# Conditioned transformer block: self and cross attention, feed-forward, routed experts

A Trainium2 kernel in raw Bass, and a series of changes to it. Each change is traced through the code, then its result is given.

The function `plan` builds one list of steps, and each engine's block walks that list and performs its own part of every step, ordered across engines by named semaphores. Attention runs in 40 rounds of four heads: PE writes scores into the three banks of `ST`, ACT applies Exp into `PT`, PE accumulates the values in `UP`, and ACT's `gather` copies `UP` to `U` once per pair of units, eight times in all. Row maxima pass through the banks of `S`, and transposes and projections take turns in `MB`. The same eight PSUM banks serve the feed-forward, context, router and expert steps through `bank(b, i)`, where `b` 0 names `ST` and `UP` and `b` 1 names `S` and `MB`. A write to a reused bank is held by a PE wait on the semaphore that the bank's last reader raises, or on one raised after that read.

## The inputs

The reference program's inputs, by name, type and shape:

~~~text
x: float32 [2, 512, 128]
ctx_1024: float32 [2, 77, 128]
cond_1024: float32 [2, 128]
L0_xcond_ln1_g: float32 [128]
L0_xcond_ln1_b: float32 [128]
L0_xcond_aff1_w: float32 [128, 256]
L0_xcond_aff1_b: float32 [256]
L0_xcond_ln2_g: float32 [128]
L0_xcond_ln2_b: float32 [128]
L0_xcond_aff2_w: float32 [128, 256]
L0_xcond_aff2_b: float32 [256]
L0_xcond_sa_qw: float32 [128, 128]
L0_xcond_sa_qb: float32 [128]
L0_xcond_sa_kw: float32 [128, 128]
L0_xcond_sa_kb: float32 [128]
L0_xcond_sa_vw: float32 [128, 128]
L0_xcond_sa_vb: float32 [128]
L0_xcond_sa_ow: float32 [128, 128]
L0_xcond_sa_ob: float32 [128]
L0_xcond_ca_qw: float32 [128, 128]
L0_xcond_ca_qb: float32 [128]
L0_xcond_ca_kw: float32 [128, 128]
L0_xcond_ca_kb: float32 [128]
L0_xcond_ca_vw: float32 [128, 128]
L0_xcond_ca_vb: float32 [128]
L0_xcond_ca_ow: float32 [128, 128]
L0_xcond_ca_ob: float32 [128]
L0_xcond_ffn_w1: float32 [128, 512]
L0_xcond_ffn_b1: float32 [512]
L0_xcond_ffn_w2: float32 [512, 128]
L0_xcond_ffn_b2: float32 [128]
L1_xcond_ln_gamma: float32 [128]
L1_xcond_ln_beta: float32 [128]
L1_xcond_Wq: float32 [128, 128]
L1_xcond_Wk: float32 [128, 128]
L1_xcond_Wv: float32 [128, 128]
L1_xcond_router_W: float32 [384, 3]
L1_xcond_router_b: float32 [3]
L1_xcond_e_w1: float32 [3, 384, 256]
L1_xcond_e_b1: float32 [3, 256]
L1_xcond_e_w2: float32 [3, 256, 128]
L1_xcond_e_b2: float32 [3, 128]
L1_xcond_gate_w1: float32 [384, 128]
L1_xcond_gate_b1: float32 [128]
L1_xcond_gate_w2: float32 [128, 128]
L1_xcond_gate_b2: float32 [128]
L1_xcond_out_w: float32 [128, 128]
L1_xcond_out_b: float32 [128]
~~~

## The kernel

This version passes the check below. Parts that the changes do not touch are left out, as marked.

~~~python
from contextlib import ExitStack
import concourse.bass as bass
from concourse import mybir
F32 = mybir.dt.float32
BF16 = mybir.dt.bfloat16
ALU = mybir.AluOpType
ACT = mybir.ActivationFunctionType
AX = mybir.AxisListType
B, L, D = 2, 512, 128
H, DH = 16, 8
LC = 77
DFF = 512
P = 128
QT = L // P
E, RH = 3, 256
RC = RH // P
NE = E * RC + 1
NF = DFF // P
EPS = 1e-5
SCALE = 1.0 / (DH ** 0.5)
SCALE1 = D ** -0.5
HEADS = 4
GROUPS = H // HEADS
PARTS = 3
Q_RUNS = [(0, 3), (1, 2), (2, 1)]
K_RUNS = [(None, 3), (None, 2), (None, 1)]
STACK_DMAS = 16 * 3
STRIP_DMAS = 16 * 2
DIRECT_DMAS = 16 * 6
STACK = 6 * DH
STRIP = 64
VECTORS = [("ln1_g", 1), ("ln1_b", 1), ("aff1_b", 2), ("ln2_g", 1), ("ln2_b", 1), ("aff2_b", 2),
# ... lines 33 to 36 left out
EARLY = [("vec", sum(n for _, n in VECTORS)), ("aff1_w", 2 * D), ("sa_qw", D), ("sa_kw", D),
         ("sa_vw", D)]
LATE = [("ctxT", B * LC), ("ca_kw", D), ("ca_vw", D), ("Wk", D), ("WqT", D), ("Wv", D),
        ("sa_ow", D), ("ca_qw", D), ("ca_ow", D), ("aff2_w", 2 * D), ("ffn_w1", DFF),
        ("ffn_w2", DFF), ("router_W", 3 * E), ("e_w1", 3 * E * RH), ("e_w2", E * RC * D),
        ("gate_w1", 3 * D), ("gate_w2", D), ("out_w", D)]
def places(fields):
    at, out = 0, {}
    for name, n in fields:
        out[name] = at
        at += n
    return out, at
VEC_AT, _ = places(VECTORS)
EARLY_AT, EARLY_N = places(EARLY)
LATE_AT, LATE_N = places(LATE)
SELF, CROSS = 0, 1
TWO_ONES = 1 + 0x3F80 / 2 ** 23
EVENTS = (4 * QT, 4)
WARM = 8
ROUND = ("M", 0, 1, "M", "V", "M", 2, "M", 3)
WITH_V = ROUND.index("V")
END = len(ROUND) - 1
HIDDEN_RING = (3, 6)
RING = 2 * GROUPS
def plan():
    steps = []
    pairs = [[(kind, b, g) for g in range(2 * r, 2 * r + 2)]
             for kind, b, r in ((SELF, 0, 0), (SELF, 0, 1), (SELF, 1, 0), (CROSS, 0, 0), (CROSS, 0, 1),
                                (SELF, 1, 1), (CROSS, 1, 0), (CROSS, 1, 1))]
    units = [unit for pair in pairs for unit in pair]
    rounds = [(u, kt) for u in units for kt in range(QT if u[0] == SELF else 1)]
    first_round = {u: n for n, (u, kt) in enumerate(rounds) if kt == 0}
    reached = {u for u in units if u[0] == SELF}
    todo = {u: list(range(EVENTS[u[0]])) for u in units}
    due = {}
    def maxima(n=1):
        for _ in range(n):
            ready = sorted((u for u in reached if todo[u]), key=lambda u: (u[0] == SELF, units.index(u)))
            if ready:
                u = ready[0]
                steps.append(("maxima", u, todo[u].pop(0)))
                if not todo[u]:
                    steps.append(("split",) + u)
    def put(n, place, *what):
        due.setdefault((n, place), []).extend(what)
    maxima(EVENTS[SELF])
    steps.append(("mrows",) + units[0])
    for _ in range(WARM):
        maxima()
        steps.append(("warm", 2))
    for n, (unit, kt) in enumerate(rounds):
        kind, b, g = unit
        if unit == (CROSS, 1, 0):
            due.clear()
            steps += [("values",) + rounds[n - 1] + (n - 1,), ("gather", SELF, 1, 1)]
            steps += [("ffn1", 0, 0), ("natural", SELF, 1, 1), ("normalise", SELF, 1, 1), ("ffn1", 0, 1)]
            steps += [("turn", SELF, 1), ("ffn1", 0, 2), ("project", SELF, 1), ("residual", SELF, 1)]
            steps += [("ffn1", 0, 3), ("queries", 1), ("rests", 1), ("strips", 1)]
            steps += [("ffn2", 0, c) for c in range(NF)]
            steps += [("norm", 1, 0), ("warm", 6), ("norm_back", 1, 0), ("context", 0)]
            reached |= {u for u in units if u[:2] == (CROSS, 1)}
            maxima(EVENTS[CROSS])
            steps += [("context_probs", 0)]
            maxima(EVENTS[CROSS])
            steps += [("mrows", CROSS, 1, 0), ("context_value", 0)]
            maxima(EVENTS[CROSS])
            steps += [("mrows", CROSS, 1, 1), ("router", 0)]
            maxima(EVENTS[CROSS])
            steps += [("mrows", CROSS, 1, 2), ("router_probs", 0), ("mrows", CROSS, 1, 3), ("warm", 14)]
        if kt == (QT if kind == SELF else 1) - 1 and g % 2 == 1:
            r = g // 2
            put(n + 1, WITH_V + 1, ("gather", kind, b, r))
            if (kind, r) == (SELF, 1):
                put(n + 1, END, ("natural", kind, b, r))
                put(n + 2, 0, ("normalise", kind, b, r))
                put(n + 2, WITH_V - 1, ("turn", kind, b))
                put(n + 2, END, ("project", kind, b))
                put(n + 3, 0, ("residual", kind, b))
                put(n + 3, 3, ("queries", b))
                put(n + 3, WITH_V + 1, ("rests", b))
                put(n + 3, WITH_V + 2, ("strips", b))
                put(n + 6, 4, ("reach", b))
            else:
                put(n + 2, 3, ("natural", kind, b, r))
                put(n + 2, WITH_V, ("normalise", kind, b, r))
            if (kind, r) == (CROSS, 1):
                put(n + 2, END, ("turn", kind, b))
                put(n + 3, 3, ("project", kind, b))
                put(n + 3, WITH_V, ("residual", kind, b))
                put(n + 4, 0, ("norm", 0, b))
                put(n + 5, END, ("norm_back", 0, b))
        ahead = rounds[n + 2][0] if n + 2 < len(rounds) else unit
        if n + 2 < len(rounds) and rounds[n + 2][1] == 0 and ahead[0] + ahead[1] < 2:
            put(n, END if ahead[0] == CROSS else WITH_V + 1, ("mrows",) + ahead)
        if CROSS in (kind, ahead[0]) and not (kind == CROSS and b == 1):
            put(n, 2, ("warm", 1))
            put(n, WITH_V + 1, ("warm", 1))
        for place, token in enumerate(ROUND):
            for step in due.pop((n, place), []):
                if step[0] == "reach":
                    reached |= {u for u in units if u[:2] == (CROSS, step[1])}
                else:
                    steps.append(step)
            if token == "M":
                maxima()
            elif token == "V" and n and unit != (CROSS, 1, 0):
                steps.append(("values",) + rounds[n - 1] + (n - 1,))
            elif token == "V":
                if n == 0:
                    steps.append(("warm", 4))
            else:
                steps.append(("scores", unit, kt, n, token))
                steps.append(("exps", unit, kt, n, token))
    steps += [("values",) + rounds[-1] + (len(rounds) - 1,), ("gather", CROSS, 1, 1)]
    steps += hidden(0, 0, 1) + [("natural", CROSS, 1, 1), ("normalise", CROSS, 1, 1)]
    steps += hidden(0, 1, 2) + [("turn", CROSS, 1)] + hidden(0, 2, 3)
    steps += [("project", CROSS, 1), ("residual", CROSS, 1)] + hidden(0, 3, 4) + [("norm", 0, 1)]
    steps += hidden(0, 4, 6) + [("norm_back", 0, 1)] + hidden(0, 6, NE)
    steps += [("ffn1", 1, c) for c in range(NF)] + [("spread", 0)]
    steps += [("ffn2", 1, c) for c in range(NF)] + [("norm", 1, 1)]
    steps += [("combine", 0, c) for c in range(4)] + [("norm_back", 1, 1)]
    steps += [("combine", 0, c) for c in range(4, E * RC)] + [("context", 1), ("routed", 0), ("out", 0)]
    steps += [("hidden_x", 1, c) for c in range(3)] + [("context_probs", 1)]
    steps += [("hidden_x", 1, 3), ("context_value", 1), ("hidden_x", 1, 4), ("hidden_x", 1, 5)]
    steps += [("hidden_ev", 1, 0), ("router", 1)] + [("hidden_ev", 1, c) for c in range(1, 4)]
    steps += [("router_probs", 1), ("hidden_ev", 1, 4), ("hidden_ev", 1, 5)] + hidden(1, 6, NE)
    steps += [("spread", 1)] + [("combine", 1, c) for c in range(E * RC)] + [("routed", 1), ("out", 1)]
    return steps
def hidden(b, first, end):
    return [(half, b, c) for c in range(first, end) for half in ("hidden_x", "hidden_ev")]
def counts(steps):
    seen, out = {}, []
    for s in steps:
        k = s[0]
        out.append(seen.get(k, 0))
        seen[k] = out[-1] + 1
    return out
def block_program(nc, x_nat, x_T, early, late, router_b, e_b2, out_T):
    steps = plan()
    nth = counts(steps)
    TURNS = {"mrows": "mT_out", "natural": "o_out", "turn": "oT_out", "project": "x_out",
             "queries": "rest_qx", "norm": "n_normed", "norm_back": "nT_out0"}
    bank_reader, before = [], None
    for st, n in zip(steps, nth):
        turn = st[0] in TURNS and (not st[0].startswith("norm") or st[1:] == (0, 0)) and st[0] != "normalise"
        bank_reader.append((turn, before))
        if turn:
            before = (TURNS[st[0]], n + 1)
    event_at, ev = {}, 0
    for s in steps:
        if s[0] == "maxima":
            event_at[s[1:]] = ev
            ev += 1
    norm_nth = {s[1:]: nth[i] for i, s in enumerate(steps) if s[0] == "norm"}
    fill_nth = {s[1:]: nth[i] for i, s in enumerate(steps) if s[0] == "gather"}
    turn_nth = {s[1:]: nth[i] for i, s in enumerate(steps) if s[0] == "turn"}
    normalise_nth = {s[1:]: nth[i] for i, s in enumerate(steps) if s[0] == "normalise"}
    residual_nth = {s[1:]: nth[i] for i, s in enumerate(steps) if s[0] == "residual"}
    ROUNDS = sum(s[0] == "scores" for s in steps) // HEADS
    CROSS_1 = ROUNDS - GROUPS
    split_nth = {s[1:]: nth[i] for i, s in enumerate(steps) if s[0] == "split"}
    mrows_nth = {s[1:]: nth[i] for i, s in enumerate(steps) if s[0] == "mrows"}
    queries_nth = {s[1]: nth[i] for i, s in enumerate(steps) if s[0] == "queries"}
    with ExitStack() as ctx:
        def sb(name, shape, dt=F32):
            return ctx.enter_context(nc.sbuf_tensor(name, shape, dt))
        def psum(name, shape, dt=F32):
            return ctx.enter_context(nc.psum_tensor(name, shape, dt))
        def sem(name):
            return ctx.enter_context(nc.semaphore(name))
# ... lines 207 to 225 left out
        QS = sb("QS", [P, B, H // 2, L], BF16)
        KS = sb("KS", [P, B, H // 2, L], BF16)
        QX = sb("QX", [P, B, H // 2, L], BF16)
        KX = sb("KX", [P, H // 2, B * LC], BF16)
# ... lines 230 to 233 left out
        VS = sb("VS", [P, B * QT, H, 32])
        VX = sb("VX", [LC, B, H, 32])
        PT = sb("PT", [P, 2, HEADS, L])
        negm = sb("negm", [P, RING, QT, 2, 2])
        mrest = sb("mrest", [P, RING, QT, 2, 2])
        mpart = sb("mpart", [P, RING, QT, 2, PARTS, 2], BF16)
        mT = sb("mT", [PARTS * HEADS, 2, L], BF16)
        U = sb("U", [P, 2, L])
        rden = sb("rden", [P, 2, QT, 8])
        O = sb("O", [P, B, QT, D])
        OT = sb("OT", [P, L])
# ... lines 245 to 266 left out
        S = psum("S", [P, 3, 512])
        ST = psum("ST", [P, 3, 512])
        UP = psum("UP", [P, 512])
        MB = psum("MB", [P, 512])
        MB16 = MB[:, :].bitcast(BF16)
        def bank(b, i):
            return [ST[:, 0, :], ST[:, 1, :], ST[:, 2, :], UP[:, :],
                    S[:, 0, :], S[:, 1, :], S[:, 2, :], MB[:, :]][4 * b + i]
        def norm_bank(site, b, i):
            return MB[:, :] if (site, b) == (0, 0) else bank(b, i)
        def hidden_bank(b, c):
            if b == 0:
                return bank(0, c % HIDDEN_RING[0])
            return [bank(0, 2), bank(0, 3), bank(0, 0), bank(0, 1), bank(1, 0), bank(1, 1)][c % HIDDEN_RING[1]]
        scr_q = nc.dram_tensor("scr_q", [B, 6, P, L], BF16, kind="Internal").ap()
        scr_k = nc.dram_tensor("scr_k", [B, 6, P, L], BF16, kind="Internal").ap()
        scr_kx = nc.dram_tensor("scr_kx", [6, P, B * LC], BF16, kind="Internal").ap()
        def ve(name, i=0, n=1):
            at = EARLY_AT["vec"] + VEC_AT[name] + i
            return w_early[:, at:at + n]
        def we(name, i=0, n=D):
            at = EARLY_AT[name] + i * D
            return w_early[:, at:at + n]
        def wl(name, i=0, n=D):
            at = LATE_AT[name] + i * D
            return w_late[:, at:at + n]
        names = """ld_x ld_early ld_xT ld_late ld_small consts ones_set zeros_set
# ... lines 294 to 298 left out
            s_ready max_out negm_out mp1 mp2 mparts mrows_ready mT_out mrows_in0 mrows_in1
            st_ready exp_out u_ready u_out nat_ready rden_out o_out turn_ready oT_out
            proj_ready x_out qx_ready qx1_out rest_qx qx2_out qx3_out
            n_ready n_stats n_aggr n_var n_rstd n_normed nT_ready nT_out0 nT_out1
            f_ready f_out f2_ready x3_out l_s_ready l_max l_sub l_exp l_sum l_rec l_p l_pT l_pT_out
            l_ev l_ev_out r_ready r_lg r_mx r_sub r_exp r_sum r_rec r_p r_pT r_pT_out
            e_ready e_out pb_ready e_scaled e2_ready rt_out g2_ready g_out d_ready d_out y_out
            stored""".split()
        s = {n: sem(n) for n in names}
        block = ctx.enter_context(nc.Block())
        def query_strips(eng, b, q):
            row = STRIP * q
            for i, times in Q_RUNS:
                eng.wait_ge(s[f"qx{i + 1}_out"], b + 1)
                for _ in range(times):
                    eng.dma_start(QX[row:row + DH, b, :, :], part[64 * q:64 * q + 64, 0, i, :]
                                  ).then_inc(s[f"strips_qx{b}{q}"], 16)
                    row += DH
        @block.sync
        def _(sp):
# ... lines 319 to 324 left out
            def stack(scr, dense, runs, done):
                at = 0
                for first, times in runs:
                    if first is None:
                        src = dense[:, 0:times, :]
                    else:
                        src = dense[:, first:first + 1, :].to_broadcast([P, times, dense.shape[2]])
                    sp.dma_start(scr[at:at + times].rearrange("i p t -> p i t"), src).then_inc(done, 16)
                    at += times
            def strips(dst, scr, done):
                for q in range(2):
                    sp.dma_start(dst[STRIP * q:STRIP * q + STACK].rearrange("p k t -> p (k t)"),
                                 scr[:, 64 * q:64 * q + 64, :].rearrange("i (d k) t -> i d (k t)", d=DH)
                                 ).then_inc(done, 16)
# ... lines 339 to 354 left out
            for i, step in enumerate(steps):
                if step[0] == "mrows":
                    k, b, g = step[1:]
                    n = nth[i]
# ... lines 359 to 373 left out
        def _(pool):
# ... lines 375 to 393 left out
            for t, lead in ((VS, B * QT), (VX, B)):
                v = t[:, :, :, :].rearrange("p a (r s j) c -> p (a r) s j c", s=2, j=HEADS)
                for sl in range(2):
                    g.memset(v[:, :, sl, :, 16 * sl + DH], 1.0).then_inc(s["ones_set"], 1)
            for i, step in enumerate(steps):
# ... lines 399 to 412 left out
                elif step[0] == "strips":
                    query_strips(pool, step[1], 1)
                elif step[0] == "norm":
                    b = step[2]
                    pool.wait_ge(s["n_var"], nth[i] + 1)
# ... lines 418 to 420 left out
        def _(pe):
# ... lines 422 to 471 left out
            def maxima(unit, e):
                kind, b, g = unit
                n = event_at[unit, e]
                if n == 0:
                    pe.wait_ge(s["rest_q"], 1)
                    pe.wait_ge(s["rest_k"], 1)
                    pe.wait_ge(s["ones_set"], 8)
                if kind == SELF:
                    pe.wait_ge(s[f"strips_{b}"], 2 * STRIP_DMAS)
                else:
                    for q in range(2):
                        pe.wait_ge(s[f"strips_qx{b}{q}"], DIRECT_DMAS)
                    pe.wait_ge(s["strips_kx"], STRIP_DMAS)
                if n == 2:
                    pe.wait_ge(s["rest_k"], B)
                if n >= 3:
                    pe.wait_ge(s["max_out"], n - 2)
                p = e % 2
                r = slice(STRIP * p, STRIP * p + STACK)
                if kind == SELF:
                    i, jj = e // 4, e // 2 % 2
                    last = mm(S[:, n % 3, :], QS[r, b, 2 * g + jj, i * P:(i + 1) * P],
                              KS[r, b, 2 * g + jj, :], start=True, stop=True)
                else:
                    for t in range(2):
                        for jj in range(2):
                            q0 = (2 * (e // 2) + t) * P
                            last = mm(S[:, n % 3, (2 * t + jj) * LC:(2 * t + jj + 1) * LC],
                                      QX[r, b, 2 * g + jj, q0:q0 + P], KX[r, 2 * g + jj, b * LC:(b + 1) * LC],
                                      start=True, stop=True)
                last.then_inc(s["s_ready"], 1)
            def scores(unit, kt, n, j):
                kind, b, g = unit
                if n == 0:
                    pe.wait_ge(s["rest_q"], B)
                    pe.wait_ge(s["small_out"], 1)
                    pe.wait_ge(s["v1_out"], 1)
                m = mrows_nth[unit]
                pe.wait_ge(s[f"mrows_in{m % 2}"], 32 * (m // 2 + 1))
                k = HEADS * n + j
                if k >= 3:
                    pe.wait_ge(s["exp_out"], k - 2)
                r = slice(STRIP * (j % 2), STRIP * (j % 2) + STACK + PARTS)
                block = 2 * g + j // 2
                if kind == SELF:
                    mm(ST[:, k % 3, :], KS[r, b, block, kt * P:(kt + 1) * P], QS[r, b, block, :],
                       start=True, stop=True).then_inc(s["st_ready"], 1)
                else:
                    mm(ST[0:LC, k % 3, :], KX[r, block, b * LC:(b + 1) * LC], QX[r, b, block, :],
                       start=True, stop=True).then_inc(s["st_ready"], 1)
            def values(unit, kt, n):
                kind, b, g = unit
                nk = QT if kind == SELF else 1
                first = g % 2 == 0 and kt == 0
                final = g % 2 == 1 and kt == nk - 1
                w = fill_nth[kind, b, g // 2]
                if first:
                    if w:
                        pe.wait_ge(s["u_out"], w)
                    else:
                        pe.wait_ge(s["v_out"], 2 * B)
                    if kind == CROSS:
                        pe.wait_ge(s["vx_out"], 2)
                        if b == 1:
                            pe.wait_ge(s["r_pT_out"], 1)
                pe.wait_ge(s["exp_out"], HEADS * (n + 1))
                for j in range(HEADS):
                    h = HEADS * g + j
                    if kind == SELF:
                        last = mm(UP[32 * j:32 * j + 32, :], VS[:, b * QT + kt, h, :], PT[:, n % 2, j, :],
                                  start=first, stop=final)
                    else:
                        last = mm(UP[32 * j:32 * j + 32, :], VX[:, b, h, :], PT[0:LC, n % 2, j, :],
                                  start=first, stop=final)
                last.then_inc(s["u_ready"], 1)
            for i, step in enumerate(steps):
                kind = step[0]
                turn, before = bank_reader[i]
                turn = turn or kind == "warm"
                if turn and before:
                    pe.wait_ge(s[before[0]], before[1])
                elif turn:
                    pe.wait_ge(s["kT1_out"], 1)
                    pe.wait_ge(s["kx_rest"], 1)
                if kind == "maxima":
                    maxima(*step[1:])
                elif kind == "warm":
                    for _ in range(step[1]):
                        mm(MB[:, :], KS[:, 0, 0, 0:P], KS[:, 0, 0, :], start=True, stop=True)
                elif kind == "scores":
                    scores(*step[1:])
                elif kind == "values":
                    values(*step[1:])
                elif kind == "mrows":
                    n = split_nth[step[1:]]
                    pe.wait_ge(s["mparts"], n + 1)
                    for t in range(QT):
                        last = nc.tensor.transpose(MB16[0:PARTS * HEADS, t * P:(t + 1) * P],
                                                   mpart[:, n % RING, t, :, :, :].rearrange("p q i j -> p (q i j)"), ident16[:, :])
                    last.then_inc(s["mrows_ready"], 1)
                elif kind == "natural":
                    n = nth[i]
                    pe.wait_ge(s["u_out"], n + 1)
                    for t in range(QT):
                        last = nc.tensor.transpose(MB[:, t * P:(t + 1) * P], U[:, n % 2, t * P:(t + 1) * P], ident[:, :])
                    last.then_inc(s["nat_ready"], 1)
                elif kind == "turn":
                    pe.wait_ge(s["o_out"], normalise_nth[step[1:] + (1,)] + 1)
                    for t in range(QT):
                        last = nc.tensor.transpose(MB[:, t * P:(t + 1) * P], O[:, step[2], t, :], ident[:, :])
                    last.then_inc(s["turn_ready"], 1)
                elif kind == "project":
                    pe.wait_ge(s["oT_out"], nth[i] + 1)
                    mm(MB[:, :], wl("sa_ow" if step[1] == SELF else "ca_ow"), OT[:, :], start=True, stop=True).then_inc(s["proj_ready"], 1)
                elif kind == "queries":
                    b = step[1]
                    pe.wait_ge(s["x_out"], residual_nth[SELF, b] + 1)
                    mm(MB[:, :], wl("ca_qw"), xT[:, b, :], start=True, stop=True).then_inc(s["qx_ready"], 1)
                elif kind == "norm":
                    site, b = step[1:]
                    if site == 0:
                        pe.wait_ge(s["x_out"], residual_nth[CROSS, b] + 1)
                        if b == 1:
                            pe.wait_ge(s["max_out"], len(event_at))
                    else:
                        pe.wait_ge(s["x3_out"], b + 1)
                    for t in range(QT):
                        last = nc.tensor.transpose(norm_bank(site, b, 0)[:, t * P:(t + 1) * P], xT[:, b, t * P:(t + 1) * P], ident[:, :])
                    last.then_inc(s["n_ready"], 1)
                elif kind == "norm_back":
                    site, b = step[1:]
                    pe.wait_ge(s["n_normed"], norm_nth[site, b] + 1)
                    for t in range(QT):
                        last = nc.tensor.transpose(norm_bank(site, b, 1)[:, t * P:(t + 1) * P], normed[:, b * QT + t, :], ident[:, :])
                    last.then_inc(s["nT_ready"], 1)
                elif kind == "ffn1":
                    b, c = step[1:]
                    if c == 0:
                        pe.wait_ge(s[f"nT_out{b}"], 1)
                        if b == 0:
                            pe.wait_ge(s["exp_out"], HEADS * CROSS_1)
                    elif b == 0 and c == 3:
                        pe.wait_ge(s["u_out"], fill_nth[SELF, 1, 1] + 1)
                    mm(bank(b, c), wl("ffn_w1", c), xnT[:, b, :], start=True, stop=True).then_inc(s["f_ready"], 1)
                elif kind == "ffn2":
                    b, c = step[1:]
                    pe.wait_ge(s["f_out"], NF * (b + 1) if c == 0 else NF * b + c + 1)
                    last = mm(bank(b, 3), wl("ffn_w2", c), hT[:, b, c, :], start=(c == 0), stop=(c == NF - 1))
                    if c == NF - 1:
                        last.then_inc(s["f2_ready"], 1)
                elif kind == "context":
                    b = step[1]
                    pe.wait_ge(s[f"nT_out{b}"], 2)
                    for t in range(QT):
                        last = mm(bank(b, 2)[:, t * LC:(t + 1) * LC], xnT[:, b, t * P:(t + 1) * P],
                                  kfold[:, b * LC:(b + 1) * LC], start=True, stop=True)
                    last.then_inc(s["l_s_ready"], 1)
                elif kind == "context_probs":
                    b = step[1]
                    pe.wait_ge(s["l_p"], b + 1)
                    for t in range(QT):
                        last = nc.tensor.transpose(bank(b, 3)[0:LC, t * P:(t + 1) * P], s1[:, b, t, :], ident[:, :])
                    last.then_inc(s["l_pT"], 1)
                elif kind == "context_value":
                    b = step[1]
                    pe.wait_ge(s["l_pT_out"], b + 1)
                    mm(bank(b, 2), v1[:, b, :], p1T[:, b, :], start=True, stop=True).then_inc(s["l_ev"], 1)
                elif kind == "router":
                    b = step[1]
                    pe.wait_ge(s["l_ev_out"], b + 1)
                    for t in range(QT):
                        o = bank(b, 3)[:, t * E:(t + 1) * E]
                        mm(o, xnT[:, b, t * P:(t + 1) * P], router_w(w_late, 0), start=True, stop=False)
                        last = mm(o, evT[:, b, t * P:(t + 1) * P], router_w(w_late, 1), start=False, stop=True)
                    last.then_inc(s["r_ready"], 1)
                elif kind == "hidden_x":
                    b, c = step[1:]
                    if c >= HIDDEN_RING[b]:
                        pe.wait_ge(s["e_out"], b * NE + c - HIDDEN_RING[b] + 1)
                    elif b == 0:
                        pe.wait_ge(s["exp_out"], HEADS * ROUNDS)
                    else:
                        for name, count in ((("rt_out", 1),), (("g_out", 1), ("d_out", 1)), (("nT_out1", 2),))[c // 2]:
                            pe.wait_ge(s[name], count)
                    mm(hidden_bank(b, c), e_w1(wl, c, 0), xnT[:, b, :], start=True, stop=False)
                elif kind == "hidden_ev":
                    b, c = step[1:]
                    pe.wait_ge(s["l_ev_out"], b + 1)
                    mm(hidden_bank(b, c), e_w1(wl, c, 1), evT[:, b, :], start=False, stop=True).then_inc(s["e_ready"], 1)
                elif kind == "router_probs":
                    b = step[1]
                    pe.wait_ge(s["r_p"], b + 1)
                    for t in range(QT):
                        last = nc.tensor.transpose(bank(b, 3)[0:E, t * P:(t + 1) * P], lg[:, b, t, :], ident[:, :])
                    last.then_inc(s["r_pT"], 1)
                elif kind == "spread":
                    b = step[1]
                    pe.wait_ge(s["e_out"], (b + 1) * NE)
                    pe.wait_ge(s["r_pT_out"], b + 1)
                    if b == 0:
                        pe.wait_ge(s["u_out"], len(fill_nth))
                    for e in range(E):
                        mm(bank(b, e), pick[:, e, :], prT[:, b, :], start=True, stop=True).then_inc(s["pb_ready"], 1)
                    mm(bank(b, 3), b2_rows[:, :], prT[:, b, :], start=True, stop=False)
                elif kind == "combine":
                    b, c = step[1:]
                    pe.wait_ge(s["e_scaled"], b * E * RC + c + 1)
                    last = mm(bank(b, 3), wl("e_w2", c), eh[:, b, c, :], start=False, stop=(c == E * RC - 1))
                    if c == E * RC - 1:
                        last.then_inc(s["e2_ready"], 1)
                elif kind == "out":
                    b = step[1]
                    mm(bank(b, 0), wl("gate_w2"), eh[:, b, E * RC, :], start=True, stop=True).then_inc(s["g2_ready"], 1)
                    pe.wait_ge(s["rt_out"], b + 1)
                    mm(bank(b, 1), wl("out_w"), rtT[:, b, :], start=True, stop=True).then_inc(s["d_ready"], 1)
        @block.scalar
        def _(act):
            a = nc.scalar.activation
            def first_part(ps, bias, dense, out_sem):
                a(dense, ps, ACT.Identity, bias=bias).then_inc(out_sem, 1)
# ... lines 692 to 695 left out
            def values_out(b):
                act.wait_ge(s["v_ready"], b + 1)
                act.wait_ge(s["ones_set"], 8)
                dst = VS[:, b * QT:(b + 1) * QT, :, :].rearrange("p a (r s j) c -> p (a r) s j c", s=2, j=HEADS)
                src = UP[:, :].rearrange("p (ar s j d) -> p ar s j d", s=2, j=HEADS, d=DH)
                for sl in range(2):
                    nc.scalar.copy(dst[:, :, sl, :, 16 * sl:16 * sl + DH], src[:, :, sl, :, :]).then_inc(s["v_out"], 1)
# ... lines 703 to 711 left out
            act.wait_ge(s["ctx_v_ready"], 1)
            dst = VX[:, :, :, :].rearrange("p a (r s j) c -> p (a r) s j c", s=2, j=HEADS)
            src = ST[0:LC, 0, 0:B * D].rearrange("p (ar s j d) -> p ar s j d", s=2, j=HEADS, d=DH)
            for sl in range(2):
                nc.scalar.copy(dst[:, :, sl, :, 16 * sl:16 * sl + DH], src[:, :, sl, :, :]).then_inc(s["vx_out"], 1)
# ... lines 717 to 721 left out
            for i, step in enumerate(steps):
                kind = step[0]
                if kind == "exps":
                    unit, kt, n, j = step[1:]
                    rows = P if unit[0] == SELF else LC
                    if n >= 2 and j == 0:
                        act.wait_ge(s["u_ready"], n - 1)
                    k = HEADS * n + j
                    act.wait_ge(s["st_ready"], k + 1)
                    a(PT[0:rows, n % 2, j, :], ST[0:rows, k % 3, :], ACT.Exp, scale=SCALE).then_inc(s["exp_out"], 1)
                elif kind == "mrows":
                    n = nth[i]
                    act.wait_ge(s["mrows_ready"], n + 1)
                    if n >= 2:
                        act.wait_ge(s[f"mrows_in{n % 2}"], 32 * (n // 2))
                    nc.scalar.copy(mT[:, n % 2, :], MB16[0:PARTS * HEADS, 0:L]).then_inc(s["mT_out"], 1)
                elif kind == "gather":
                    n = nth[i]
                    unit_n = last_round(steps, step)
                    act.wait_ge(s["u_ready"], unit_n + 1)
                    if n >= 2:
                        act.wait_ge(s["nat_ready"], n - 1)
                    nc.scalar.copy(U[:, n % 2, :], UP[:, :]).then_inc(s["u_out"], 1)
                elif kind == "turn":
                    act.wait_ge(s["turn_ready"], nth[i] + 1)
                    if nth[i]:
                        act.wait_ge(s["proj_ready"], nth[i])
                    nc.scalar.copy(OT[:, :], MB[:, :]).then_inc(s["oT_out"], 1)
                elif kind == "queries":
# ... lines 751 to 754 left out
                    first_part(MB[:, :], ve("ca_qb"), part[:, 0, 0, :], s["qx1_out"])
                elif kind == "norm_back":
                    site, b = step[1:]
                    act.wait_ge(s["nT_ready"], norm_nth[site, b] + 1)
# ... lines 759 to 762 left out
                    a(xnT[:, b, :], norm_bank(site, b, 1), ACT.Identity, bias=bias, scale=scale).then_inc(s[f"nT_out{b}"], 1)
                elif kind == "ffn1":
                    b, c = step[1:]
                    act.wait_ge(s["f_ready"], b * NF + c + 1)
                    a(hT[:, b, c, :], bank(b, c), ACT.Gelu, bias=ve("ffn_b1", c)).then_inc(s["f_out"], 1)
                elif kind == "context":
                    b = step[1]
                    act.wait_ge(s["l_sub"], b + 1)
                    a(s1[:, b, :, :], s1[:, b, :, :], ACT.Exp, scale=SCALE1).then_inc(s["l_exp"], 1)
                elif kind == "context_probs":
                    b = step[1]
                    act.wait_ge(s["l_pT"], b + 1)
                    nc.scalar.copy(p1T[:, b, :], bank(b, 3)[0:LC, :]).then_inc(s["l_pT_out"], 1)
                elif kind == "context_value":
                    b = step[1]
                    act.wait_ge(s["l_ev"], b + 1)
                    nc.scalar.copy(evT[:, b, :], bank(b, 2)).then_inc(s["l_ev_out"], 1)
                elif kind == "router":
                    b = step[1]
                    act.wait_ge(s["r_sub"], b + 1)
                    a(lg[:, b, :, :], lg[:, b, :, :], ACT.Exp).then_inc(s["r_exp"], 1)
                elif kind == "hidden_ev":
                    b, c = step[1:]
                    act.wait_ge(s["e_ready"], nth[i] + 1)
                    a(eh[:, b, c, :], hidden_bank(b, c), ACT.Silu, bias=hbias[:, c, b:b + 1]).then_inc(s["e_out"], 1)
                elif kind == "out":
                    b = step[1]
# ... lines 790 to 792 left out
        def _(dve):
# ... lines 794 to 812 left out
            def later_parts(ps, bias, dense, rem, n, outs):
                first, r, second, third = [s[x] for x in outs]
                dve.wait_ge(first, n)
                v.scalar_tensor_tensor(rem, ps, bias, dense[:, 0, :], ALU.add, ALU.subtract).then_inc(r, 1)
                dve.wait_ge(r, n)
                v.tensor_copy(dense[:, 1, :], rem).then_inc(second, 1)
                dve.wait_ge(second, n)
                v.tensor_tensor(dense[:, 2, :], rem, dense[:, 1, :], ALU.subtract).then_inc(third, 1)
            Q_OUTS = ("q1_out", "rest_q", "q2_out", "q3_out")
            K_OUTS = ("k1_out", "rest_k", "k2_out", "k3_out")
# ... lines 823 to 834 left out
            for b in range(B):
                hp = ST[:, 1, at:at + B * NE].rearrange("p (c b) -> p c b", b=B)
                v.tensor_tensor(hbias[:, 0:NE - 1, b], hp[:, 0:NE - 1, b], ve("e_b1", 0, NE - 1), ALU.add)
                v.tensor_tensor(hbias[:, NE - 1:NE, b], hp[:, NE - 1:NE, b], ve("gate_b1"), ALU.add)
# ... lines 839 to 842 left out
            for i, step in enumerate(steps):
# ... lines 844 to 935 left out
                elif kind == "router_probs":
# ... lines 937 to 943 left out
                    dve.wait_ge(s["r_pT"], b + 1)
                    v.tensor_copy(prT[:, b, :], bank(b, 3)[0:E, :]).then_inc(s["r_pT_out"], 1)
                elif kind == "spread":
                    b = step[1]
# ... lines 948 to 963 left out
def e_w1(wl, c, part):
    if c == E * RC:
        return wl("gate_w1", part)
    return wl("e_w1", (part * E + c // RC) * RC + c % RC)
def router_w(w_late, part):
    at = LATE_AT["router_W"] + part * E
    return w_late[:, at:at + E]
def last_round(steps, gather):
    _, kind, b, r = gather
    return max(s[3] for s in steps if s[0] == "values" and s[1] == (kind, b, 2 * r + 1))
def modulation(dve, v, s, aff, lnA, lnB, ps, ve, site, bias, g, bb, out_sem):
    for i in range(2):
        last = v.tensor_scalar(aff[:, site, i, :], ps[:, B * i:B * i + B], ve(bias, i), None, ALU.add)
    last.then_inc(s["mod_step"], 1)
    dve.wait_ge(s["mod_step"], 2 * site + 1)
    v.tensor_scalar(lnA[:, site, :], aff[:, site, 0, :], ve(g), None, ALU.mult)
    v.tensor_scalar(lnB[:, site, :], aff[:, site, 0, :], ve(bb), None, ALU.mult).then_inc(s["mod_step"], 1)
    dve.wait_ge(s["mod_step"], 2 * site + 2)
    v.tensor_tensor(lnB[:, site, :], lnB[:, site, :], aff[:, site, 1, :], ALU.add).then_inc(out_sem, 1)
def kernel(**inputs):
# ... lines 984 to 994 left out
    def wide(w):
        n = w.shape[0] // P
        return w.reshape(n, P, -1).transpose(1, 0, 2).reshape(P, -1)
# ... lines 998 to 1012 left out
    args = [nc.dram_tensor(k, v.shape, mybir.dt.from_np(v.dtype), kind="ExternalInput").ap() for k, v in feeds.items()]
    out = nc.dram_tensor("out_T", (B, D, L), F32, kind="ExternalOutput").ap()
# ... lines 1015 to 1018 left out
~~~

## The check

Each version is built for the chip and then run in the instruction-level simulator with its race detector on. The run must end, and the outputs must be finite and agree with the reference within bounds. A version can fail by a data race (a PSUM bank conflict among them), a semaphore race, a deadlock, NaN or inf, wrong values, a read of memory that it has not written, or a refusal by the build. The simulator fills memory that was never written with NaN and refuses most reads of bytes that still belong to an earlier tile.

## Change 1, to the kernel above

~~~diff
--- before.py
+++ after.py
@@ -148,11 +148,11 @@
                 steps.append(("scores", unit, kt, n, token))
                 steps.append(("exps", unit, kt, n, token))
     steps += [("values",) + rounds[-1] + (len(rounds) - 1,), ("gather", CROSS, 1, 1)]
-    steps += hidden(0, 0, 1) + [("natural", CROSS, 1, 1), ("normalise", CROSS, 1, 1)]
-    steps += hidden(0, 1, 2) + [("turn", CROSS, 1)] + hidden(0, 2, 3)
-    steps += [("project", CROSS, 1), ("residual", CROSS, 1)] + hidden(0, 3, 4) + [("norm", 0, 1)]
-    steps += hidden(0, 4, 6) + [("norm_back", 0, 1)] + hidden(0, 6, NE)
-    steps += [("ffn1", 1, c) for c in range(NF)] + [("spread", 0)]
+    steps += hidden(0, 4, 5) + [("natural", CROSS, 1, 1), ("normalise", CROSS, 1, 1)]
+    steps += hidden(0, 5, 6) + [("turn", CROSS, 1)] + hidden(0, 6, 7)
+    steps += [("project", CROSS, 1), ("residual", CROSS, 1), ("router", 0), ("norm", 0, 1)]
+    steps += [("router_probs", 0), ("spread", 0), ("norm_back", 0, 1)]
+    steps += [("ffn1", 1, c) for c in range(NF)]
     steps += [("ffn2", 1, c) for c in range(NF)] + [("norm", 1, 1)]
     steps += [("combine", 0, c) for c in range(4)] + [("norm_back", 1, 1)]
     steps += [("combine", 0, c) for c in range(4, E * RC)] + [("context", 1), ("routed", 0), ("out", 0)]
~~~

The change rewrites the tail of the plan so that batch 0 lists hidden chunks 4 to 6, a router, router_probs and an earlier spread, leaving the middle of the plan and all waits untouched. Two things are to be checked: whether every e_out count that hidden_x and spread await is reached by earlier steps, and whether the r_ready and r_pT_out counts match the router and router_probs steps listed.

The middle of the plan lists no `hidden_x` or `hidden_ev` step, so `e_out` is 0 when PE has issued the `values` of the last round. The next PE step is now `hidden_x` with `b` 0 and `c` 4. Since 4 is not below `HIDDEN_RING[0]`, which is 3, PE executes `pe.wait_ge(s["e_out"], b * NE + c - HIDDEN_RING[b] + 1)`, a wait for 0 + 4 - 3 + 1 = 2.

ACT raises `e_out` once per chunk, in `hidden_ev`. Its first `hidden_ev` waits for `e_ready` 1, and PE raises `e_ready` in its own `hidden_ev`, the step behind the stalled wait. PE needs two `e_out`, ACT needs one `e_ready`, and the circle is closed. The eighth `nat_ready`, from the `natural` of (CROSS, 1, 1), is behind the same wait.

Batch 0 now has two `router` and two `router_probs` steps, against waits that count `b + 1`. Three listed chunks also cannot give `spread` its 7 `e_out`. These faults lie later in PE's order and are never reached.

Verdict: it deadlocks.

Result: the version deadlocked.

~~~text
DeadlockException: Deadlock detected!
simulate(): machine quiescent with 29 timeline(s) still parked — deadlock:
  core 0 I-161: parked on SemWait { wait: SyncWait { sync_type: semaphore, id: 225, ant_name: Some("y_out"), wait_mode: sem_ge_imm, wait_value: Some(1), wait_reg: None }, receive_overhead_ns: 0 }
  core 0 I-2081: parked on DeviceAcquire { device: Engine { engine: PE, component: WAIT_STAGE }, role: OTHER, parts: DeviceParts { mask: 65535, mode: 0 } }
  core 0 I-2081: parked on SemWait { wait: SyncWait { sync_type: semaphore, id: 216, ant_name: Some("e_out"), wait_mode: sem_ge_imm, wait_value: Some(2), wait_reg: None }, receive_overhead_ns: 29 }
  core 0 I-2083: parked on DeviceAcquire { device: Engine { engine: PE, component: WAIT_STAGE }, role: OTHER, parts: DeviceParts { mask: 65535, mode: 0 } }
[cut]
~~~

## Change 2, to the kernel above

~~~diff
--- before.py
+++ after.py
@@ -56,6 +56,7 @@
 ROUND = ("M", 0, 1, "M", "V", "M", 2, "M", 3)
 WITH_V = ROUND.index("V")
 END = len(ROUND) - 1
+EARLY_HIDDEN = 4
 HIDDEN_RING = (3, 6)
 RING = 2 * GROUPS
 def plan():
@@ -93,16 +94,17 @@
             steps += [("turn", SELF, 1), ("ffn1", 0, 2), ("project", SELF, 1), ("residual", SELF, 1)]
             steps += [("ffn1", 0, 3), ("queries", 1), ("rests", 1), ("strips", 1)]
             steps += [("ffn2", 0, c) for c in range(NF)]
-            steps += [("norm", 1, 0), ("warm", 6), ("norm_back", 1, 0), ("context", 0)]
             reached |= {u for u in units if u[:2] == (CROSS, 1)}
+            steps += [("norm", 1, 0), ("warm", 6)]
             maxima(EVENTS[CROSS])
-            steps += [("context_probs", 0)]
+            steps += [("norm_back", 1, 0), ("context", 0), ("hidden_x", 0, 0)]
             maxima(EVENTS[CROSS])
-            steps += [("mrows", CROSS, 1, 0), ("context_value", 0)]
+            steps += [("hidden_x", 0, 1), ("context_probs", 0), ("mrows", CROSS, 1, 0)]
             maxima(EVENTS[CROSS])
-            steps += [("mrows", CROSS, 1, 1), ("router", 0)]
+            steps += [("context_value", 0), ("mrows", CROSS, 1, 1)]
             maxima(EVENTS[CROSS])
-            steps += [("mrows", CROSS, 1, 2), ("router_probs", 0), ("mrows", CROSS, 1, 3), ("warm", 14)]
+            steps += [("hidden_ev", 0, 0), ("hidden_ev", 0, 1), ("mrows", CROSS, 1, 2)]
+            steps += hidden(0, 2, 3) + [("mrows", CROSS, 1, 3)] + hidden(0, 3, EARLY_HIDDEN)
         if kt == (QT if kind == SELF else 1) - 1 and g % 2 == 1:
             r = g // 2
             put(n + 1, WITH_V + 1, ("gather", kind, b, r))
@@ -148,11 +150,11 @@
                 steps.append(("scores", unit, kt, n, token))
                 steps.append(("exps", unit, kt, n, token))
     steps += [("values",) + rounds[-1] + (len(rounds) - 1,), ("gather", CROSS, 1, 1)]
-    steps += hidden(0, 0, 1) + [("natural", CROSS, 1, 1), ("normalise", CROSS, 1, 1)]
-    steps += hidden(0, 1, 2) + [("turn", CROSS, 1)] + hidden(0, 2, 3)
-    steps += [("project", CROSS, 1), ("residual", CROSS, 1)] + hidden(0, 3, 4) + [("norm", 0, 1)]
-    steps += hidden(0, 4, 6) + [("norm_back", 0, 1)] + hidden(0, 6, NE)
-    steps += [("ffn1", 1, c) for c in range(NF)] + [("spread", 0)]
+    steps += hidden(0, 4, 5) + [("natural", CROSS, 1, 1), ("normalise", CROSS, 1, 1)]
+    steps += hidden(0, 5, 6) + [("turn", CROSS, 1)] + hidden(0, 6, 7)
+    steps += [("project", CROSS, 1), ("residual", CROSS, 1), ("router", 0), ("norm", 0, 1)]
+    steps += [("router_probs", 0), ("spread", 0), ("norm_back", 0, 1)]
+    steps += [("ffn1", 1, c) for c in range(NF)]
     steps += [("ffn2", 1, c) for c in range(NF)] + [("norm", 1, 1)]
     steps += [("combine", 0, c) for c in range(4)] + [("norm_back", 1, 1)]
     steps += [("combine", 0, c) for c in range(4, E * RC)] + [("context", 1), ("routed", 0), ("out", 0)]
@@ -511,6 +513,8 @@
                 k = HEADS * n + j
                 if k >= 3:
                     pe.wait_ge(s["exp_out"], k - 2)
+                if n == CROSS_1:
+                    pe.wait_ge(s["e_out"], EARLY_HIDDEN)
                 r = slice(STRIP * (j % 2), STRIP * (j % 2) + STACK + PARTS)
                 block = 2 * g + j // 2
                 if kind == SELF:
@@ -639,6 +643,8 @@
                 elif kind == "router":
                     b = step[1]
                     pe.wait_ge(s["l_ev_out"], b + 1)
+                    if b == 0:
+                        pe.wait_ge(s["u_out"], len(fill_nth))
                     for t in range(QT):
                         o = bank(b, 3)[:, t * E:(t + 1) * E]
                         mm(o, xnT[:, b, t * P:(t + 1) * P], router_w(w_late, 0), start=True, stop=False)
@@ -648,8 +654,13 @@
                     b, c = step[1:]
                     if c >= HIDDEN_RING[b]:
                         pe.wait_ge(s["e_out"], b * NE + c - HIDDEN_RING[b] + 1)
-                    elif b == 0:
-                        pe.wait_ge(s["exp_out"], HEADS * ROUNDS)
+                    if b == 0:
+                        if c == 2:
+                            pe.wait_ge(s["l_ev_out"], 1)
+                        elif c >= EARLY_HIDDEN:
+                            pe.wait_ge(s["exp_out"], HEADS * ROUNDS)
+                    elif c >= HIDDEN_RING[b]:
+                        pass
                     else:
                         for name, count in ((("rt_out", 1),), (("g_out", 1), ("d_out", 1)), (("nT_out1", 2),))[c // 2]:
                             pe.wait_ge(s[name], count)
@@ -668,8 +679,6 @@
                     b = step[1]
                     pe.wait_ge(s["e_out"], (b + 1) * NE)
                     pe.wait_ge(s["r_pT_out"], b + 1)
-                    if b == 0:
-                        pe.wait_ge(s["u_out"], len(fill_nth))
                     for e in range(E):
                         mm(bank(b, e), pick[:, e, :], prT[:, b, :], start=True, stop=True).then_inc(s["pb_ready"], 1)
                     mm(bank(b, 3), b2_rows[:, :], prT[:, b, :], start=True, stop=False)
~~~

The change moves four batch-0 hidden chunks ahead of the last CROSS rounds, moves router and router_probs after them, lists spread earlier in the tail, and adjusts several waits. Two things are to be checked: whether the ST banks written by the early hidden_x steps are read out before scores reuses them, and whether r_pT_out, awaited by values in batch 1's CROSS rounds, is raised by a step not dependent on those rounds.

Early chunks 0 to 3 write `hidden_bank(0, c)`, which is banks 0, 1, 2, 0 of `ST`. ACT's Silu reads each one and raises `e_out`, and chunk 3 waits for `e_out` 1 before it takes bank 0 again. `CROSS_1` is 40 - 4 = 36, and the scores of round 36 wait for `e_out` 4, so all four reads are over before `scores` writes there. This place holds.

In round 37 the token "V" issues `values` for round 36. Its unit is (CROSS, 1, 0), so `first` is true and PE executes `pe.wait_ge(s["r_pT_out"], 1)`. DVE raises `r_pT_out` in `router_probs`, after `r_pT` 1 from PE's transposes. That step now stands in the tail, after the `values` of round 39.

PE therefore waits for DVE's copy, and the copy waits for transposes that sit behind PE's wait. The `natural` of (CROSS, 1, 0) is placed in round 39, so `nat_ready` stays at 6 and its `normalise` has no seventh. ACT waits for `st_ready` 151, also behind PE. The kernel cannot proceed.

Verdict: it deadlocks.

Result: the version deadlocked.

~~~text
DeadlockException: Deadlock detected!
simulate(): machine quiescent with 10 timeline(s) still parked — deadlock:
  Core 0: DVE waits for PE, PE waits for DVE.
  Core 0: DVE is stuck at I-3311 (Reciprocal, kernel.py:875): nat_ready (Sem169) is 6 and must be >= 7. PE I-2049 (Matmult, kernel.py:580) would add 1, but comes 29 instructions after I-2010, where PE is stuck; 1 more instruction would add to it.
  Core 0: PE is stuck at I-2010 (EventSemaphore, just before kernel.py:548): r_pT_out (Sem214) is 0 and must be >= 1. DVE I-3348 (TensorCopy, kernel.py:954) would add 1, but comes 23 instructions after I-3311, where DVE is stuck; 1 more instruction would add to it.
[cut]
~~~

## Change 3, to the kernel above

~~~diff
--- before.py
+++ after.py
@@ -668,8 +668,6 @@
                     b = step[1]
                     pe.wait_ge(s["e_out"], (b + 1) * NE)
                     pe.wait_ge(s["r_pT_out"], b + 1)
-                    if b == 0:
-                        pe.wait_ge(s["u_out"], len(fill_nth))
                     for e in range(E):
                         mm(bank(b, e), pick[:, e, :], prT[:, b, :], start=True, stop=True).then_inc(s["pb_ready"], 1)
                     mm(bank(b, 3), b2_rows[:, :], prT[:, b, :], start=True, stop=False)
~~~

The change removes the wait on u_out that spread makes for batch 0, leaving its waits on e_out and r_pT_out. Two things are to be checked: whether an earlier PE wait already orders the last gather's copy out of UP before spread writes bank(0, 3), and whether the e_out wait covers every reader of the ST banks that the pick matmuls overwrite.

`bank(0, 3)` is `UP`. PE last fills it in the `values` of round 39, and ACT reads it in the eighth `gather`, `nc.scalar.copy(U[:, n % 2, :], UP[:, :]).then_inc(s["u_out"], 1)`, which brings `u_out` to 8. The `natural` of (CROSS, 1, 1) has `n` equal to 7, so its `pe.wait_ge(s["u_out"], n + 1)` asks for 8. It precedes `spread` in PE's list. `len(fill_nth)` is also 8, so the deleted line asked for a count already reached. The PE steps between the two write `ST`, `S` and `MB`, not `UP`. The Trainium skill, in "PSUM — Partial Sum Buffer", states that an increment attached to an engine instruction fires on its completion, so the read is over.

The `pick` matmuls write banks 0 to 2 of `ST`. Exp read them last in round 39, and `hidden_x` for chunks 0 to 2 waits for `exp_out` 160. The remaining readers are seven Silu calls, each raising `e_out`, and `spread` waits for `(b + 1) * NE` = 7. Every reader is covered.

Verdict: it passes the check.

Result: the version passed the check.

## Change 4, to the kernel above

~~~diff
--- before.py
+++ after.py
@@ -56,6 +56,7 @@
 ROUND = ("M", 0, 1, "M", "V", "M", 2, "M", 3)
 WITH_V = ROUND.index("V")
 END = len(ROUND) - 1
+EARLY_HIDDEN = 4
 HIDDEN_RING = (3, 6)
 RING = 2 * GROUPS
 def plan():
@@ -93,16 +94,17 @@
             steps += [("turn", SELF, 1), ("ffn1", 0, 2), ("project", SELF, 1), ("residual", SELF, 1)]
             steps += [("ffn1", 0, 3), ("queries", 1), ("rests", 1), ("strips", 1)]
             steps += [("ffn2", 0, c) for c in range(NF)]
-            steps += [("norm", 1, 0), ("warm", 6), ("norm_back", 1, 0), ("context", 0)]
             reached |= {u for u in units if u[:2] == (CROSS, 1)}
+            steps += [("norm", 1, 0), ("warm", 6)]
             maxima(EVENTS[CROSS])
-            steps += [("context_probs", 0)]
+            steps += [("norm_back", 1, 0), ("context", 0), ("hidden_x", 0, 0)]
             maxima(EVENTS[CROSS])
-            steps += [("mrows", CROSS, 1, 0), ("context_value", 0)]
+            steps += [("hidden_x", 0, 1), ("context_probs", 0), ("mrows", CROSS, 1, 0)]
             maxima(EVENTS[CROSS])
-            steps += [("mrows", CROSS, 1, 1), ("router", 0)]
+            steps += [("context_value", 0), ("mrows", CROSS, 1, 1)]
             maxima(EVENTS[CROSS])
-            steps += [("mrows", CROSS, 1, 2), ("router_probs", 0), ("mrows", CROSS, 1, 3), ("warm", 14)]
+            steps += [("hidden_ev", 0, 0), ("hidden_ev", 0, 1), ("mrows", CROSS, 1, 2)]
+            steps += hidden(0, 2, 3) + [("mrows", CROSS, 1, 3)] + hidden(0, 3, EARLY_HIDDEN)
         if kt == (QT if kind == SELF else 1) - 1 and g % 2 == 1:
             r = g // 2
             put(n + 1, WITH_V + 1, ("gather", kind, b, r))
@@ -148,11 +150,11 @@
                 steps.append(("scores", unit, kt, n, token))
                 steps.append(("exps", unit, kt, n, token))
     steps += [("values",) + rounds[-1] + (len(rounds) - 1,), ("gather", CROSS, 1, 1)]
-    steps += hidden(0, 0, 1) + [("natural", CROSS, 1, 1), ("normalise", CROSS, 1, 1)]
-    steps += hidden(0, 1, 2) + [("turn", CROSS, 1)] + hidden(0, 2, 3)
-    steps += [("project", CROSS, 1), ("residual", CROSS, 1)] + hidden(0, 3, 4) + [("norm", 0, 1)]
-    steps += hidden(0, 4, 6) + [("norm_back", 0, 1)] + hidden(0, 6, NE)
-    steps += [("ffn1", 1, c) for c in range(NF)] + [("spread", 0)]
+    steps += hidden(0, 4, 5) + [("natural", CROSS, 1, 1), ("normalise", CROSS, 1, 1)]
+    steps += hidden(0, 5, 6) + [("turn", CROSS, 1)] + hidden(0, 6, 7)
+    steps += [("project", CROSS, 1), ("residual", CROSS, 1), ("router", 0), ("norm", 0, 1)]
+    steps += [("router_probs", 0), ("spread", 0), ("norm_back", 0, 1)]
+    steps += [("ffn1", 1, c) for c in range(NF)]
     steps += [("ffn2", 1, c) for c in range(NF)] + [("norm", 1, 1)]
     steps += [("combine", 0, c) for c in range(4)] + [("norm_back", 1, 1)]
     steps += [("combine", 0, c) for c in range(4, E * RC)] + [("context", 1), ("routed", 0), ("out", 0)]
@@ -511,6 +513,8 @@
                 k = HEADS * n + j
                 if k >= 3:
                     pe.wait_ge(s["exp_out"], k - 2)
+                if n == CROSS_1:
+                    pe.wait_ge(s["e_out"], EARLY_HIDDEN)
                 r = slice(STRIP * (j % 2), STRIP * (j % 2) + STACK + PARTS)
                 block = 2 * g + j // 2
                 if kind == SELF:
@@ -533,7 +537,7 @@
                     if kind == CROSS:
                         pe.wait_ge(s["vx_out"], 2)
                         if b == 1:
-                            pe.wait_ge(s["r_pT_out"], 1)
+                            pe.wait_ge(s["l_pT_out"], 1)
                 pe.wait_ge(s["exp_out"], HEADS * (n + 1))
                 for j in range(HEADS):
                     h = HEADS * g + j
@@ -639,6 +643,8 @@
                 elif kind == "router":
                     b = step[1]
                     pe.wait_ge(s["l_ev_out"], b + 1)
+                    if b == 0:
+                        pe.wait_ge(s["u_out"], len(fill_nth))
                     for t in range(QT):
                         o = bank(b, 3)[:, t * E:(t + 1) * E]
                         mm(o, xnT[:, b, t * P:(t + 1) * P], router_w(w_late, 0), start=True, stop=False)
@@ -648,8 +654,13 @@
                     b, c = step[1:]
                     if c >= HIDDEN_RING[b]:
                         pe.wait_ge(s["e_out"], b * NE + c - HIDDEN_RING[b] + 1)
-                    elif b == 0:
-                        pe.wait_ge(s["exp_out"], HEADS * ROUNDS)
+                    if b == 0:
+                        if c == 2:
+                            pe.wait_ge(s["l_ev_out"], 1)
+                        elif c >= EARLY_HIDDEN:
+                            pe.wait_ge(s["exp_out"], HEADS * ROUNDS)
+                    elif c >= HIDDEN_RING[b]:
+                        pass
                     else:
                         for name, count in ((("rt_out", 1),), (("g_out", 1), ("d_out", 1)), (("nT_out1", 2),))[c // 2]:
                             pe.wait_ge(s[name], count)
~~~

The change moves four batch-0 hidden chunks before the last CROSS rounds and the batch-0 router after them, and values now waits on l_pT_out instead of r_pT_out. Two things are to be checked: whether l_pT_out covers the last read of UP before values overwrites it, and whether the waits on l_ev_out and e_out keep hidden_x, context_value and scores apart in the ST banks.

`context_probs` transposes into `bank(0, 3)`, which is `UP`. ACT copies it with `nc.scalar.copy(p1T[:, b, :], bank(b, 3)[0:LC, :]).then_inc(s["l_pT_out"], 1)`. The batch 0 `router` and `router_probs`, which also use `UP`, now follow the `values` of round 39. Between that copy and the `values` of round 36 no step uses `UP`, so `l_pT_out` 1 marks its last read. The later `router` waits for `u_out` 8, the eighth `gather`.

Chunks 0 and 1 take `ST` banks 0 and 1 after `norm_back` waited on `n_normed` and `context` waited for `nT_out0` 2. Bank 2 passes from `context` to `context_value`, which stands behind the wait of `context_probs` for `l_p` and itself waits for `l_pT_out`. ACT copies it to `evT` and raises `l_ev_out`, and `hidden_x` with `c == 2` waits for that. Chunk 3 reuses bank 0 after `e_out` 1.

Round 36 equals `CROSS_1`, so its scores wait for `e_out` 4 and find all four Silu reads finished. Chunks 4 to 6 wait for `e_out` 2, 3, 4 and `exp_out` 160. Each bank changes hands behind a wait.

Verdict: it passes the check.

Result: the version passed the check.

## Change 5, on top of change 4

~~~diff
--- before.py
+++ after.py
@@ -643,8 +643,6 @@
                 elif kind == "router":
                     b = step[1]
                     pe.wait_ge(s["l_ev_out"], b + 1)
-                    if b == 0:
-                        pe.wait_ge(s["u_out"], len(fill_nth))
                     for t in range(QT):
                         o = bank(b, 3)[:, t * E:(t + 1) * E]
                         mm(o, xnT[:, b, t * P:(t + 1) * P], router_w(w_late, 0), start=True, stop=False)
@@ -679,8 +677,6 @@
                     b = step[1]
                     pe.wait_ge(s["e_out"], (b + 1) * NE)
                     pe.wait_ge(s["r_pT_out"], b + 1)
-                    if b == 0:
-                        pe.wait_ge(s["u_out"], len(fill_nth))
                     for e in range(E):
                         mm(bank(b, e), pick[:, e, :], prT[:, b, :], start=True, stop=True).then_inc(s["pb_ready"], 1)
                     mm(bank(b, 3), b2_rows[:, :], prT[:, b, :], start=True, stop=False)
~~~

The change deletes the batch-0 waits on u_out from both router and spread. Two things are to be checked: whether the wait in the last natural step already orders the final gather's copy to U before router writes bank(0, 3), which is UP, and whether r_pT_out orders the read of the router_probs transposes before spread writes that bank.

In the tail the `natural` of (CROSS, 1, 1) stands after chunk 4, and the batch 0 `router` stands after `residual`. That `natural` is the eighth, with `n` 7, so PE has executed `pe.wait_ge(s["u_out"], n + 1)` for 8 before it reaches `router`. ACT's eighth `gather` attaches the increment to the copy that reads `UP`. The PE steps in between are chunks 5 and 6 in `ST` and `turn` and `project` in `MB`. `router` therefore finds `UP` already read, and the deleted count, `len(fill_nth)` = 8, adds nothing.

`router_probs` waits for `r_p` 1 and then transposes into `bank(0, 3)[0:E]`. DVE reads the result with `v.tensor_copy(prT[:, b, :], bank(b, 3)[0:E, :]).then_inc(s["r_pT_out"], 1)`. The only `router_probs` listed ahead of `spread` is batch 0's, and `spread` waits for `r_pT_out` 1, so its `b2_rows` matmul follows that read.

Its other wait asks for `e_out` 7. Four early chunks and three tail chunks supply exactly 7, which frees the `ST` banks. Both writes to `UP` stay ordered.

Verdict: it passes the check.

Result: the version passed the check.
